# A change to a kernel

A Trainium2 kernel in raw Bass. Each change is traced through the code before it is run; then its result is given, and at the end why.

## The inputs

From the reference program:

~~~python
kernel_name = 'mk_xattn_seq_d4_seqx_r4_88f8f2'
~~~

The reference program's inputs, by name, type and shape:

~~~text
x: float32 [32, 128, 1024]
ctx_4096: float32 [32, 128, 1024]
mask_Bx1x4096_ff1: float32 [32, 1, 1024]
L0_xattn_W_in: float32 [384, 128]
L0_xattn_b_in: float32 [384]
L0_xattn_W_out: float32 [128, 128]
L0_xattn_b_out: float32 [128]
L1_xattn_Wq: float32 [1024, 1024]
L1_xattn_Aq: float32 [1024, 16]
L1_xattn_Bq: float32 [16, 1024]
L1_xattn_Wk: float32 [1024, 256]
L1_xattn_Ak: float32 [1024, 16]
L1_xattn_Bk: float32 [16, 256]
L1_xattn_Wv: float32 [1024, 256]
L1_xattn_Av: float32 [1024, 16]
L1_xattn_Bv: float32 [16, 256]
L1_xattn_Wo: float32 [1024, 1024]
L1_xattn_Ao: float32 [1024, 16]
L1_xattn_Bo: float32 [16, 1024]
L2_xattn_W_in: float32 [384, 128]
L2_xattn_b_in: float32 [384]
L2_xattn_W_out: float32 [128, 128]
L2_xattn_b_out: float32 [128]
L3_xattn_W1: float32 [6, 6]
L3_xattn_g1: float32 [6]
L3_xattn_b1: float32 [6]
L3_xattn_W2: float32 [3, 6]
L3_xattn_g2: float32 [3]
L3_xattn_b2: float32 [3]
L3_xattn_W3: float32 [1, 3]
L3_xattn_g3: float32 [1]
L3_xattn_b3: float32 [1]
~~~

## The kernel

This version passes the check below. Parts that the changes do not touch are left out, as marked.

~~~python
import numpy as np
import concourse.bass as bass
from concourse import mybir
from contextlib import ExitStack
B, C, T = 32, 128, 1024
H0, CHUNK = 8, 64
D0 = C // H0
NH, NKV = 32, 8
HD = T // NH
R = 16
LORA = 32.0 / 16.0
KNN = 30
EPS = 1e-5
NEG = -1.0e9
TINY = 1e-20
P = 128
NT = T // P
KC = T // P
ROUNDS = 4
PAIRS = NT * KNN
PIECES, PW = 5, PAIRS // 5
NOH = 3
GROUPS = 12
GROWS = 4 * KNN
OHROWS = GROWS // GROUPS
ROUNDER = 12582912.0
DVE_STEPS = 17
AHEAD = 4
def program(nc, x_in, ctx_in, mask_in, w_in, b_qkv, w_out, wq, wk, wv, wo, at, bq, bk, bv, bo,
            mlp_k, consts, out, NB=B):
    f32, u32, bf16 = mybir.dt.float32, mybir.dt.uint32, mybir.dt.bfloat16
    ALU, ACT, AX = mybir.AluOpType, mybir.ActivationFunctionType, mybir.AxisListType
    TOTAL = NB * PAIRS
# ... lines 34 to 40 stand in the diff
    NCH = COLS // CW
    PCH = PCOLS // CW
    stack = ExitStack()
    with stack:
        def sb(name, shape, dt=f32):
            return stack.enter_context(nc.sbuf_tensor(name, shape, dt))
        def sem(name):
            return stack.enter_context(nc.semaphore(name))
        table_dram = nc.dram_tensor("x3T_scratch", [NB, T, C], f32).ap()
# ... lines 50 to 56 stand in the diff
        Wq = arena[:, o:o + KC * T].rearrange("p (k n) -> p k n", k=KC); o += KC * T
        Wo = arena[:, o:o + KC * T].rearrange("p (k n) -> p k n", k=KC); o += KC * T
        Wk = arena[:, o:o + KC * 256].rearrange("p (k n) -> p k n", k=KC); o += KC * 256
        Wv = arena[:, o:o + KC * 256].rearrange("p (k n) -> p k n", k=KC); o += KC * 256
        tab_flat = arena[:, o:o + NT * C]
        o += NT * C
        xxrow = arena[:, o:o + T]; o += T
        SPARE = o
        o = 3 * B * PAIRS
        ctx = arena[:, o:o + T]
        X0 = arena[:, o + T:o + 2 * T]
        X1 = sb("X1", [P, T])
        VW = D0 + 1
        V2W = 64 * 2 * VW
        V1W = NKV * (HD + 1)
        reg = sb("reg", [P, 3 * T + V1W + V2W])
        q_sb, kT = reg[:, 0:T], reg[:, T:2 * T]
        hT_flat = reg[:, 2 * T:3 * T]
        hT = hT_flat.rearrange("p (k n) -> p k n", k=KC)
        tab = hT_flat.rearrange("p (t r) -> p t r", t=NT)
        q1 = kT
        V1 = reg[:, 3 * T:3 * T + V1W].rearrange("p (h d) -> p h d", d=HD + 1)
        V2 = reg[:, 3 * T + V1W:3 * T + V1W + V2W].rearrange("p (c e d) -> p c e d", e=2, d=VW)
        kexp = sb("kexp", [P, 2048])
        OT = sb("OT", [P, T])
        ctxT = sb("ctxT", [P, NT, P])
        S01 = sb("S01", [P, 2 * T])
        S = [S01[:, n * T:(n + 1) * T] for n in range(2)]
        ET = sb("ET", [P, T])
        two = lambda w: w.rearrange("p (a n) -> p a n", a=2)
# ... lines 87 to 89 left out
        roots_of = two(arena[:, SPARE:SPARE + 2 * PAIRS])
        sq_zy, factor = two(tab_flat[:, 0:2 * PAIRS]), two(tab_flat[:, 2 * PAIRS:4 * PAIRS])
        hyp, offset = sq_zy[:, 0, :], sq_zy[:, 1, :]
        pd01 = sb("pd01", [P, 2 * T])
        pd = [pd01[:, n * T:(n + 1) * T] for n in range(2)]
        gat = sb("gat", [P, 4 * T])
        OHW = OHROWS * 2 * P
        oh = [gat[:, :].bitcast(bf16)[:, n * OHW:(n + 1) * OHW] for n in range(NOH)]
        k1_plain = gat[:, 4 * T - 256:4 * T]
# ... lines 99 to 105 left out
        maskT = sb("maskT", [P, T])
# ... lines 107 to 116 left out
        on = [sb(f"on{n}", [P, 256]) for n in range(2)]
# ... lines 118 to 125 left out
        con = sb("con", [P, consts.shape[1]])
# ... lines 127 to 146 left out
        LROWS = [slice(64 * r, 64 * r + R) for r in range(2)]
        loraA = [reg[rows, 0:3072] for rows in LROWS]
        loraO = [kexp[rows, 0:1024] for rows in LROWS]
        loraB = [gat[rows, 0:2560] for rows in LROWS]
        def pb(name, n):
            return stack.enter_context(nc.psum_tensor(name, [P, 512 * n], f32))
        SC = [pb("SCA", 2), pb("SCB", 2)]
        TP = pb("TP", 2)
# ... lines 155 to 186 left out
            "own_saved", "rel_done", "sq_in", "atan_in", "sph_done", "crd_done"))
        rel_step, side_step, turn_step, div_in, div_done = (sem(n) for n in (
            "rel_step", "side_step", "turn_step", "div_in", "div_done"))
        part_ld = [sem(f"part_ld{q}") for q in range(PARTS)]
        mlp_ld, stat_in, stat_ps, tstd_done, coef_done, h3_st, att_ld, att_lin, att_in, att_exp = (sem(n) for n in (
            "mlp_ld", "stat_in", "stat_ps", "tstd_done", "coef_done", "h3_st", "att_ld", "att_lin", "att_in", "att_exp"))
        l1_ready, l1_seen, h1_lin, h1_done, l2_ready, h2_done, a2_lin, a2_done, l3_ready, l3_seen, h3_done = (
            sem(n) for n in ("l1_ready", "l1_seen", "h1_lin", "h1_done", "l2_ready", "h2_done", "a2_lin", "a2_done",
                             "l3_ready", "l3_seen", "h3_done"))
        lh_step, lh_done, attn_done, attT_ready, ba_done, bd_done, a_done = (sem(n) for n in (
            "lh_step", "lh_done", "attn_done", "attT_ready", "ba_done", "bd_done", "a_done"))
        chunk_ready, wt_done, fin_ready, out_done = (sem(n) for n in (
            "chunk_ready", "wt_done", "fin_ready", "out_done"))
        idl_ld, x3T_ld, x3_ld, out_st = ([sem(f"{w}{n}") for n in range(2)] for w in (
            "idl_ld", "x3T_ld", "x3_ld", "out_st"))
        chan = lambda rows, n, width: arena[0:rows, bass.ds(n * width, width)]
        hstat = reg[:, 0:2 * 6 * NCH].rearrange("p (j n) -> p j n", j=2)
        MK = kexp[:, 0:mlp_k.shape[1]]
        o = 0
        k1 = MK[0:GR, o:o + 5 * 2 * GR].rearrange("p (a n) -> p a n", a=5); o += 5 * 2 * GR
        k2 = MK[0:GR, o:o + 2 * GR].rearrange("p (h n) -> p h n", h=2); o += 2 * GR
        k3 = MK[0:GR, o:o + G]; o += G
        group_mean = MK[0:GR, o:o + GR]; o += GR
        all_mean = MK[0:G, o:o + P]; o += P
        g1, b1, g2, b2, g3, b3 = (MK[:, o + a:o + b] for a, b in ((0, 2), (2, 4), (4, 5), (5, 6), (6, 7), (7, 8)))
        L1w = ET[0:GR, 0:2 * GR]
        act2 = [S[0], S[1], pd[0]]
# ... lines 214 to 221 stand in the diff
        BD = [free[0:GROWS, n * UC * 64:(n + 1) * UC * 64].rearrange("r (h p j l) -> r h p j l", h=2, p=32, l=LV)
              for n in range(2)]
        WT = [w.rearrange("p (l c j) -> p l c j", l=LV, j=4) for w in (free[:, 8192:12288], reg[:, 0:4096])]
        X3D = [w.rearrange("p (l c) -> p l c", l=LV) for w in (free[:, 12288:14336], kexp[:, :])]
        A1 = [gat[0:GROWS, n * 2048:(n + 1) * 2048].rearrange("r (h p c) -> r h p c", h=2, p=16) for n in range(2)]
        BA = [w[0:GROWS, :].rearrange("r (c l) -> r c l", l=LV) for w in (S01, pd01)]
        ob = [X1[:, :], ET[:, :]]
        x3b = [ctx, X0]
        idl = [ctxT[:, :, :].rearrange("p t c -> p (t c)")[0:GROWS, n * 256:(n + 1) * 256] for n in range(2)]
        Ltmp = ctxT[:, :, :].rearrange("p t c -> p (t c)")[0:GROWS, 512:768]
        Lf = [maskT[0:GROWS, n * 256:(n + 1) * 256] for n in range(2)]
        Hf = [maskT[0:GROWS, 512 + n * 256:768 + n * 256] for n in range(2)]
        attn = [OT[:, n * PAIRS:(n + 1) * PAIRS].rearrange("p (t k) -> p t k", t=NT) for n in range(2)]
        attT = [TP[0:GROWS, n * 512:n * 512 + 256] for n in range(2)]
        FIN = [PD, MISC]
        hmv = small[:, 0:4].rearrange("p (j s) -> p j s", j=2)
        stat, mean, tstd, dev = (small[:, o:o + 2] for o in (4, 6, 8, 10))
        gain, shift = small[:, 12:16], small[:, 16:20]
        def roots(act, i):
            act.wait_ge(sq_in, i + 1)
            nc.scalar.activation(roots_of, roots_of, ACT.Sqrt)
            nc.scalar.activation(hyp, hyp, ACT.Sqrt)
            nc.scalar.activation(rel_x, rel_x, ACT.Abs).then_inc(sqrt_done, 1)
        def angles(act, i):
            act.wait_ge(atan_in, i + 1)
            nc.scalar.activation(sph[:, 1:3, :], sph[:, 1:3, :], ACT.Arctan).then_inc(atan_done, 1)
        BLK = stack.enter_context(nc.Block())
        waited = sem("waited")
        def settle(eng):
            eng.sem_inc(waited, 1)
        WCHUNKS = [(W, kc, w) for W, w in ((Wk, NKV * HD), (Wv, NKV * HD), (Wq, T), (Wo, T)) for kc in range(KC)]
        A_OF = [{id(Wq): a[:, 0:1024], id(Wk): a[:, 1024:2048], id(Wv): a[:, 2048:3072], id(Wo): o}
                for a, o in zip(loraA, loraO)]
        B_OF = [{id(Wq): b[:, 0:1024], id(Wk): b[:, 1024:1280], id(Wv): b[:, 1280:1536], id(Wo): b[:, 1536:2560]}
                for b in loraB]
        N_WLD = 16 * 6
        @BLK.sync
        def _(sp):
            for r in range(2):
                sp.dma_start(loraA[r].rearrange("r (n k) -> r n k", n=3), at[0:3, :, :].rearrange("n r k -> r n k"))\
                    .then_inc(lora_ld, 16)
                sp.dma_start(loraO[r], at[3, :, :]).then_inc(lora_ld, 16)
                for (lo, hi), d in (((0, 1024), bq), ((1024, 1280), bk), ((1280, 1536), bv), ((1536, 2560), bo)):
                    sp.dma_start(loraB[r][:, lo:hi], d).then_inc(lora_ld, 16)
            for n, (W, d) in enumerate(((Wk, wk), (Wv, wv), (Wq, wq), (Wo, wo))):
                sp.dma_start(W, d.rearrange("(k p) n -> p k n", p=P)).then_inc(w1_ld[n], 16)
            for n in range(2):
                sp.dma_start(WL[n][:, 0:384], w_in[n, :, :]).then_inc(w_ld, 16)
            sp.dma_start(WL[0][:, 384:512], w_out[0, :, :]).then_inc(w_ld, 16)
            sp.dma_start(WL[1][:, 384:512], w_out[1, :, :]).then_inc(w_ld, 16)
            sp.dma_start(bL[:, :, :], b_qkv).then_inc(w_ld, 16)
# ... lines 273 to 279 stand in the diff
                sp.dma_start(lo_dram, loT[:, :]).then_inc(lo_st, 16)
                sp.dma_start(idx_dram[b, :, :], idT[:, :]).then_inc(id_st, 16)
                sp.wait_ge(lo_st, i * 16 + 16)
                sp.wait_ge(id_st, i * 16 + 16)
                for n in range(GROUPS):
                    if n == NOH:
                        store_spherical(i - 1, spherical_of)
                    sp.wait_ge(nb_ready, i * GROUPS + n + 1)
                    sp.dma_start(oh[n % NOH], lo_dram[n * OHROWS:(n + 1) * OHROWS, :].rearrange("r c -> (r c)")
                                 .partition_broadcast(P)).then_inc(oh_ld[n % NOH], 16)
            def rounds(i):
                mrow = mask_in[i, :, :]
                halves = mrow.rearrange("a (c h k) -> a c h k", h=2, k=CHUNK)
                sp.wait_ge(bias_ready, i + 1)
                sp.wait_ge(res_done, i + 1)
                for h in range(2):
                    sp.dma_start(mb[96 + 3 * h:99 + 3 * h, :].rearrange("p (c k) -> p c k", k=CHUNK),
                                 halves[0, :, h, :].partition_broadcast(3)).then_inc(mask_ld, 16)
                sp.dma_start(maskT[:, :], mrow[0, :].partition_broadcast(P)).then_inc(mask_ld, 16)
                spread(i, (i + NB - 1) % NB, (i + NB - 3) % NB)
            with sp.Fori(0, NB // 2) as pair:
                for u in range(2):
                    rounds(pair * 2 + u)
            sp.wait_ge(pair_ready, 4 * NB)
            sp.wait_ge(sph_st, 16 * NB)
            load_part(sp, 0)
            sp.wait_ge(oproj_ready, 3 * NB)
            sp.dma_start(MK, mlp_k).then_inc(mlp_ld, 16)
            spread(NB, NB - 1, NB - 3)
            for q in range(1, PARTS - 1):
# ... lines 310 to 315 left out
            load_part(sp, PARTS - 1)
            for q in range(PARTS):
                sp.wait_ge(l3_seen, (q + 1) * PCH // 2)
                sp.dma_start(h3_dram[q, :, :, :, :].rearrange("f g p w -> (f g) (p w)"),
                             arena[0:G, q * PCOLS:(q + 1) * PCOLS]).then_inc(h3_st, 16)
                sp.wait_ge(h3_st, 16 * (q + 1))
                for f in range(PIECES):
                    sp.dma_start(att_part(q).rearrange("p (b f w) -> p b f w", f=PIECES, w=PW)[:, :, f, :],
# ... lines 324 to 341 left out
            with sp.Fori(0, NB // 2 - 1) as pair:
# ... lines 343 to 353 left out
        def _(pool):
# ... lines 355 to 394 left out
            def sides(i, part=None):
# ... lines 396 to 412 left out
                if part in (None, 2):
                    done(G_.tensor_scalar(flag, rel_x, 0.0, None, ALU.is_lt))
                    done(G_.tensor_tensor(flag, flag, factor[:, 1, :], ALU.mult))
                    done(G_.tensor_scalar(offset, rel_zy[:, 1, :], 0.0, -float(np.pi), ALU.is_lt, ALU.mult))
                    done(G_.tensor_scalar(offset, offset, 1.0, float(np.pi / 2), ALU.mult, ALU.add))
# ... lines 418 to 457 left out
            def consume(i, n):
# ... lines 459 to 468 left out
                pairs = slice(2 * n * OHROWS, 2 * (n + 1) * OHROWS)
# ... lines 470 to 551 left out
            with pool.Fori(0, NB // 2) as pair:
# ... lines 553 to 578 left out
            with pool.Fori(0, NB // 2) as pair:
# ... lines 580 to 582 left out
        def _(pe):
            mm = nc.tensor.matmul
            pe.wait_ge(lora_ld, 16 * 12)
            for n, (W, kc, w) in enumerate(WCHUNKS):
                if n >= 2:
                    pe.wait_ge(lora_done, n - 1)
                for c in range(0, w, 512):
                    r = c // 512 if w > 512 else n % 2
                    last = mm(SC[n % 2][:, c:min(c + 512, w)], A_OF[r][id(W)][:, kc * P:(kc + 1) * P],
# ... lines 592 to 594 left out
            for n in range(2):
                last = mm(MISC[:, n:n + 1], WL[n][:, 384:512], bL[:, n, 2:3], start=True, stop=True)
# ... lines 597 to 599 left out
            def norms(b, part, behind=None):
# ... lines 601 to 603 left out
                if part < 2:
                    last = mm(PD[0:96, :], ones96, X0[:, part * 512:(part + 1) * 512], start=True, stop=True)
                else:
                    for t in range(NT):
                        last = mm(PD[:, t:t + 1], X0[:, t * P:(t + 1) * P], negone, start=True, stop=True)
                last.then_inc(xx_ready, 1)
            def distance(b, t, h, behind=None):
# ... lines 611 to 616 left out
                mm(PD[:, :], ctx[:, t * P:(t + 1) * P], ctx[:, h * 512:(h + 1) * 512], start=True, stop=False)
                mm(PD[:, :], row_sel, xxs[:, h * 512:(h + 1) * 512], start=False, stop=True).then_inc(pd_ready, 1)
# ... lines 619 to 622 left out
            def split(i):
                pe.wait_ge(gather_ready, i + 1)
                pe.wait_ge(nb_used, i * GROUPS + 1)
                for n, w in enumerate((lof, idxf)):
                    flat = w[:, :, :].rearrange("p t k -> p (t k)")
                    for half in range(2):
                        last = nc.tensor.transpose(MISC[0:GROWS, n * 256 + half * P:n * 256 + (half + 1) * P],
                                                   flat[:, half * GROWS:(half + 1) * GROWS], ident)
                last.then_inc(split_ready, 1)
            def fill(i, n, place, ahead=0):
                pe.wait_ge(oh_done, i * GROUPS + n + 1)
                pe.wait_ge(nb_used, i * GROUPS + n + 1 - ahead)
                for kk in range(OHROWS):
                    for half in range(2):
                        o = (2 * kk + half) * 3 * NT
                        for part in range(3):
                            last = mm(place[:, o:o + 3 * NT], oh[n % NOH][:, kk * 256 + half * P:kk * 256 + (half + 1) * P],
# ... lines 640 to 651 left out
            def rounds(i):
                def keys(s):
# ... lines 654 to 657 left out
                    for h in range(2):
                        last = mm(SC[1][:, h * 512:(h + 1) * 512], WL[s][:, 128:256], ctx[:, h * 512:(h + 1) * 512],
                                  start=True, stop=True)
                    last.then_inc(k_ready, 1)
                def queries(s):
# ... lines 663 to 666 left out
                    for h in range(2):
                        last = mm(SC[0][:, h * 512:(h + 1) * 512], WL[s][:, 0:128], ctx[:, h * 512:(h + 1) * 512],
                                  start=True, stop=True)
                    last.then_inc(q_ready, 1)
                def chunk_values(s):
                    pe.wait_ge(*((proj_evac, i * 2 + 1) if s else (oproj_used, i + 1)))
                    own = WL[s][:, 256:384].rearrange("p (q e d) -> p q e d", e=2, d=D0)
                    for n in range(T // CHUNK):
                        for h in range(2):
                            last = mm(TP[64 * h:64 * h + 64, n * 64:(n + 1) * 64],
                                      ctx[:, n * CHUNK:(n + 1) * CHUNK], own[:, :, h, :], start=True, stop=True)
                    last.then_inc(v_ready, 1)
                def turn_context():
                    pe.wait_ge(v2_evac, i * 2 + 1)
                    for t in range(NT):
                        last = nc.tensor.transpose(TP[:, t * P:(t + 1) * P], ctx[:, t * P:(t + 1) * P], ident)
                    last.then_inc(ctxT_ready, 1)
                def turn_hidden():
                    pe.wait_ge(v2_evac, i * 2 + 2)
                    pe.wait_ge(xl_done, i * 2 + 2)
                    for kc in range(KC):
                        last = nc.tensor.transpose(TP[:, kc * P:(kc + 1) * P], X1[:, kc * P:(kc + 1) * P], ident)
                    last.then_inc(hT_ready, 1)
                def full_keys():
                    pe.wait_ge(ctxT_evac, i + 1)
                    pe.wait_ge(et_evac, i * 24 + 12)
                    for c in range(2):
                        for kc in range(KC):
                            last = mm(SC[1][:, c * P:(c + 1) * P], Wk[:, kc, c * P:(c + 1) * P], ctxT[:, kc, :],
                                      start=(kc == 0), stop=(kc == KC - 1))
                    last.then_inc(k_ready, 1)
                def full_values():
                    pe.wait_ge(ctxT_evac, i + 1)
                    pe.wait_ge(et_evac, i * 24 + 12)
                    for kc in range(KC):
                        last = mm(SC[1][:, 512:768], ctxT[:, kc, :], Wv[:, kc, :], start=(kc == 0), stop=(kc == KC - 1))
                    last.then_inc(v1_ready, 1)
                def query_pair(pair, behind):
                    pe.wait_ge(hT_evac, i + 1)
                    pe.wait_ge(*behind)
                    for c in (2 * pair, 2 * pair + 1):
                        for kc in range(KC):
                            last = mm(PD[:, c % 2 * P:(c % 2 + 1) * P], Wq[:, kc, c * P:(c + 1) * P],
                                      hT[:, kc, :], start=(kc == 0), stop=(kc == KC - 1))
                    last.then_inc(pair_ready, 1)
                def scores(s, g):
                    pe.wait_ge(et_evac, i * 24 + 8 * s + 2 * g + 2)
                    if s == 2:
# ... lines 715 to 717 left out
                        for b in range(2):
                            c = 2 * g + b
                            for half in range(2):
                                rows, o = slice(64 * half, 64 * half + 64), half * 512 + b * 256
                                last = mm(SC[g % 2][:, o:o + 256], q1[rows, c * P:(c + 1) * P],
                                          kexp[rows, (c // 4) * 256:(c // 4 + 1) * 256], start=True, stop=True)
# ... lines 724 to 734 left out
                    for half in range(2):
                        mm(SC[g % 2][:, half * 512:(half + 1) * 512], side[:, :],
                           bias.unsqueeze(2).broadcast_to([6, 2, 4, CHUNK]), start=True, stop=False)
                    wide = kexp[:, (g % 2) * T:(g % 2 + 1) * T].rearrange("p (h t) -> p h t", h=4)
                    for j in range(4):
                        for half in range(2):
                            k = j ^ half
                            c, o, rows = 4 * g + k, half * 512 + (j // 2) * 256, slice(64 * half, 64 * half + 64)
                            last = mm(SC[g % 2][64 * (k % 2):64 * (k % 2) + 64, o:o + 256],
                                      q_sb[rows, c * CHUNK:(c + 1) * CHUNK], wide[rows, :, k * CHUNK:(k + 1) * CHUNK],
# ... lines 745 to 747 left out
                def turn_probs(s, h):
                    pe.wait_ge(exp_done, i * 24 + 8 * s + h + 1)
                    for j in range(4):
                        o = h % 2 * 512 + j * P
                        last = nc.tensor.transpose(SC[h // 2 % 2][:, o:o + P], S[h // 2 % 2][:, o:o + P], ident)
                    last.then_inc(probsT_ready, 1)
                def weigh(s, h):
# ... lines 755 to 767 left out
                    for b in range(2):
                        if s == 2:
                            c = 2 * g + b
                            for j in (2 * bank, 2 * bank + 1):
                                o = bank * 512 + b * 256 + j % 2 * P
                                d = base + (4 * b + j) * (HD + 1)
                                last = mm(TP[:, d:d + HD + 1], ET[:, o:o + P],
                                          V1[:, c // 4 * 4 + j, :], start=True, stop=True)
                            continue
                        for pair in (2 * bank, 2 * bank + 1):
                            for half in range(2):
                                o = bank * 512 + b * 256 + pair % 2 * P + 64 * half
                                d = base + (4 * b + pair) * 2 * VW
                                last = mm(TP[64 * half:64 * half + 64, d:d + 2 * VW],
                                          ET[:, o:o + 64],
                                          V2[:, (4 * g + 2 * b + half) * 4 + pair, :, :].rearrange("p e d -> p (e d)"),
                                          start=True, stop=True)
                    last.then_inc(av_ready, 1)
                def outputs(n):
                    pe.wait_ge(norm_done, i * 12 + n + 1)
                    for b in range(2):
                        o = n % 2 * 512 + b * P
                        last = nc.tensor.transpose(TP[:, o:o + P], on[n % 2][:, b * P:(b + 1) * P], ident)
                    last.then_inc(ot_ready, 1)
                def project(s):
                    pe.wait_ge(ot_evac, i * 12 + 4 * s + 4)
                    for h in range(2):
                        last = mm(TP[:, h * 512:(h + 1) * 512], WL[s][:, 384:512], OT[:, h * 512:(h + 1) * 512],
                                  start=True, stop=True)
                    last.then_inc(oproj_ready, 1)
                def project_full(h):
                    pe.wait_ge(ot_evac, i * 12 + 12)
                    pe.wait_ge(et_evac, i * 24 + 26)
                    for c in range(KC):
                        last = mm(SC[0][:, h * 512:(h + 1) * 512], OT[:, c * P:(c + 1) * P],
# ... lines 803 to 910 left out
                distance(i, 7, 1, (pd_evac, i * 16 + 15))
                fill(i, 10, MISC)
                turn_probs(2, 5)
                turn_probs(2, 6)
                norms(i + 1, 0, (pd_evac, i * 16 + 16))
                turn_probs(2, 7)
                weigh(2, 4)
                weigh(2, 5)
                weigh(2, 6)
                weigh(2, 7)
                norms(i + 1, 1, (xx_evac, i * 3 + 4))
                fill(i, 11, MISC)
                outputs(10)
                outputs(11)
                norms(i + 1, 2, (xx_evac, i * 3 + 5))
                project_full(0)
                project_full(1)
                distance(i + 1, 0, 0, (xx_evac, i * 3 + 6))
                distance(i + 1, 0, 1, (pd_evac, i * 16 + 17))
            with pe.Fori(0, NB // 2) as pair:
                for u in range(2):
                    rounds(pair * 2 + u)
            pe.wait_ge(pd_evac, NB * 16 + 2)
            x3_half(NB, 0)
            x3_half(NB, 1, (tab_done, NB * 2 + 1))
            split(NB)
            pe.wait_ge(split_evac, NB + 1)
# ... lines 938 to 948 stand in the diff
                pe.wait_ge(l1_seen, n + 1)
                first_layer(n, n % 2)
            for n in range(PCH - AHEAD, GROUPS):
                fill(NB, n, (MISC, PD)[n % 2], 1)
            def second_layer(n, u):
# ... lines 954 to 961 stand in the diff
                    pe.wait_ge(stat_in, 2 * l + n + 1)
                    if l < 2:
                        w = 2 - l
                        mm(PD[0:GR, 0:w], group_mean, stat[0:GR, 0:w], start=True, stop=True).then_inc(stat_ps, 1)
                    else:
# ... lines 967 to 992 stand in the diff
                for u in range(PCH // 2):
                    n = i * (PCH // 2) + u
                    pe.wait_ge(a2_done, n + 1)
                    pe.wait_ge(h3_done, n + 1)
                    for h in range(2):
                        last = mm(SC[u % 2][0:G, h * CW:(h + 1) * CW], k3, act2[u % 3][0:GR, h * CW:(h + 1) * CW],
                                  start=True, stop=True)
                    last.then_inc(l3_ready, 1)
            norm_sums(2)
            def transposes(i, par):
                pe.wait_ge(attn_done, i + 1)
                pe.wait_ge(ba_done, i * 2 + 2)
                for half in range(2):
                    last = nc.tensor.transpose(attT[par][:, half * P:(half + 1) * P],
                                               attn[par][:, 4 * half:4 * half + 4, :].rearrange("p t k -> p (t k)"), ident)
                last.then_inc(attT_ready, 1)
            def chunk(i, c):
                v = c // 2
                pe.wait_ge(a_done, i * 8 + c + 17)
                if c % 2 == 0:
                    pe.wait_ge(bd_done, i * 4 + v + 5)
                pe.wait_ge(wt_done, i * 8 + c + 1)
                settle(pe)
                for p in range(16):
                    for h in range(2):
                        last = mm(SC[c % 2][64 * h:64 * h + 64, p * 64:(p + 1) * 64], A1[c % 2][:, h, p, :],
# ... lines 1019 to 1021 left out
            def final(i, par, k, half, piece):
                if piece == 0:
                    pe.wait_ge(wt_done, i * 8 + 4 * half + 6)
                    if half == 0:
# ... lines 1026 to 1028 left out
                for l in range(4 * piece, 4 * piece + 4):
                    for h in range(2):
                        last = mm(FIN[h][:, half * 256:(half + 1) * 256], X3D[par][64 * h:64 * h + 64, l, :],
                                  WT[half][64 * h:64 * h + 64, l, :, :].rearrange("p c j -> p (c j)"),
# ... lines 1033 to 1066 left out
            with pe.Fori(0, (NB - 4) // 4) as four:
# ... lines 1068 to 1072 left out
        def _(act):
# ... lines 1074 to 1107 left out
            def rounds(i):
                def key_evacuate(s):
# ... lines 1110 to 1112 left out
                    A(kT, SC[1][:, :], ACT.Identity, bias=bL[:, s, 1:2]).then_inc(k_evac, 1)
                    act.wait_ge(k_evac, i * 3 + 2 * s + 1)
                def query_evacuate(s):
# ... lines 1116 to 1118 left out
                    A(q_sb, SC[0][:, :], ACT.Identity, bias=bqs[:, s:s + 1], scale=0.25).then_inc(q_evac, 1)
                def value_evacuate(s):
                    act.wait_ge(v_ready, i * 2 + s + 1)
                    for h in range(2):
                        rows = slice(64 * h, 64 * h + 64)
                        last = A(V2[rows, :, h, 0:D0], TP[rows, :].rearrange("p (c d) -> p c d", d=D0), ACT.Copy)
                    last.then_inc(v2_evac, 1)
                def expand(s, g):
                    act.wait_ge(scores_ready, i * 24 + 1 + max(0, 8 * s + 2 * g - 2))
                    for h in range(4):
                        o = (g % 2) * T + h * 256
                        last = A(kexp[:, o:o + 256], kT[:, g * 256:(g + 1) * 256], ACT.Copy, scale=headmask[:, h:h + 1])
                    last.then_inc(kexp_done, 1)
                def context_evacuate():
# ... lines 1133 to 1135 left out
                    A(ctxT[:, :, :].rearrange("p t c -> p (t c)"), TP[:, :], ACT.Copy).then_inc(ctxT_evac, 1)
                def hidden_evacuate():
                    act.wait_ge(table_st, i * 16 + 16)
                    act.wait_ge(hT_ready, i + 1)
                    A(hT_flat, TP[:, :], ACT.Copy).then_inc(hT_evac, 1)
                def full_key_evacuate():
                    act.wait_ge(k_ready, i * 3 + 2)
                    A(k1_plain, SC[1][:, 0:256], ACT.Copy).then_inc(k_evac, 1)
                    act.wait_ge(k_evac, i * 3 + 2)
                def full_value_evacuate():
                    act.wait_ge(v1_ready, i + 1)
                    A(V1[:, :, 0:HD], SC[1][:, 512:768].rearrange("p (h d) -> p h d", d=HD), ACT.Copy).then_inc(v1_evac, 1)
# ... lines 1148 to 1158 left out
                def exponentials(s, h):
                    keys, g, half = (P if s == 2 else CHUNK), h // 2 % 2, h % 2
                    act.wait_ge(front_done, i * 12 + 4 * s + h // 2 + 1)
                    for r in range(half * 512 // keys, (half + 1) * 512 // keys):
                        last = A(S[g][:, r * keys:(r + 1) * keys], SC[g][:, r * keys:(r + 1) * keys],
                                 ACT.Exp, bias=mx[g][:, r:r + 1])
                    last.then_inc(exp_done, 1)
                def evict(s, h):
# ... lines 1167 to 1169 left out
                    A(ET[:, o:o + 512], SC[h // 2 % 2][:, o:o + 512], ACT.Copy).then_inc(et_evac, 1)
                def output(n):
                    act.wait_ge(ot_ready, i * 12 + n + 1)
                    A(OT[:, n % 4 * 256:(n % 4 + 1) * 256], TP[:, n % 2 * 512:n % 2 * 512 + 256],
# ... lines 1174 to 1189 left out
                def project_evacuate(s, y):
                    act.wait_ge(oproj_ready, i * 3 + s + 1)
                    A(y[:, :], TP[:, :], ACT.Identity, bias=bof[:, s:s + 1]).then_inc(proj_evac, 1)
# ... lines 1193 to 1341 left out
            with act.Fori(0, NB // 2) as pair:
# ... lines 1343 to 1354 left out
            act.sem_inc(h1_lin, 2)
            act.sem_inc(h3_done, 2)
            def norm_root(l, rows):
                act.wait_ge(stat_ps, 2 * l + 2)
                w = 2 if l == 0 else 1
                A(tstd[0:rows, 0:w], PD[0:rows, 0:w], ACT.Sqrt, bias=eps[0:rows, :]).then_inc(tstd_done, 1)
                act.wait_ge(coef_done, l + 2)
            norm_root(0, GR)
            with act.Fori(0, NCH // 2) as i:
                for u in range(2):
                    n = i * 2 + u
                    act.wait_ge(l1_ready, n + NCH + 1)
                    act.wait_ge(l2_ready, n + 1)
                    for h in range(2):
                        last = A(S[u][0:GR, h * CW:(h + 1) * CW], SC[u][0:GR, h * CW:(h + 1) * CW], ACT.Identity,
                                 scale=gain[0:GR, h:h + 1], bias=shift[0:GR, h:h + 1])
                    last.then_inc(h1_lin, 1)
            norm_root(1, GR)
            def second_norm(n, u):
                act.wait_ge(l3_ready, n + 1)
                settle(act)
                A(act2[u % 3][0:GR, :], chan(GR, n, 2 * CW), ACT.Identity,
                  scale=gain[0:GR, 2:3], bias=shift[0:GR, 2:3]).then_inc(a2_lin, 1)
            def logits(n, u):
                act.wait_ge(l3_ready, n + 4)
                settle(act)
                A(chan(G, n, 2 * CW), SC[u % 2][0:G, :], ACT.Copy).then_inc(h3_done, 1)
            def third_part(first, last):
                for u in range(PCH // 2):
                    if not last or u + 2 < PCH // 2:
# ... lines 1385 to 1388 left out
            if PARTS > 1:
                with act.Fori(0, PARTS - 1) as i:
                    third_part(i * (PCH // 2), False)
            third_part((PARTS - 1) * (PCH // 2), True)
            norm_root(2, P)
            act.wait_ge(att_ld, 16 * PIECES * PARTS)
            for q in range(PARTS):
# ... lines 1396 to 1399 left out
            for q in range(PARTS):
                exponentials(q)
            def blocks(i, v, part):
                half, w = v // 2, v % 2
                if part == 0:
                    act.wait_ge(ba_done, i * 2 + half + 5)
                    act.wait_ge(chunk_ready, i * 8 + 2 * v + 2)
                src = BA[half].rearrange("r (h p) l -> r h p l", h=2)[:, :, 32 * w:32 * w + 32, :]
                for j in (2 * part, 2 * part + 1):
                    last = A(BD[v % 2][:, :, :, j, :], src, ACT.Copy, scale=blockmask[0:GROWS, j:j + 1])
                if part:
                    last.then_inc(bd_done, 1)
            def columns(i, c):
                half = c // 4
                act.wait_ge(chunk_ready, i * 8 + c + 5)
                if c % 4 == 0:
                    act.wait_ge(fin_ready, i * 2 + half + 3)
                A(WT[half][:, :, c % 4 * 16:c % 4 * 16 + 16, :].rearrange("p l c j -> p l (c j)"),
                  SC[c % 2][:, :].rearrange("p (n l) -> p l n", l=LV), ACT.Copy).then_inc(wt_done, 1)
            def aggregate(i, last=False):
                for v in (1, 2):
                    blocks(i, v, 0)
                    blocks(i, v, 1)
                    columns(i, 2 * v - 2)
                    columns(i, 2 * v - 1)
                blocks(i, 3, 0)
                columns(i, 4)
                blocks(i, 3, 1)
                columns(i, 5)
                if not last:
                    blocks(i + 1, 0, 0)
                    blocks(i + 1, 0, 1)
# ... lines 1432 to 1435 left out
            blocks(0, 0, 0)
            blocks(0, 0, 1)
            with act.Fori(0, NB // 4 - 1) as four:
# ... lines 1439 to 1444 left out
        def _(dve):
# ... lines 1446 to 1453 left out
            for n, (W, kc, w) in enumerate(WCHUNKS):
# ... lines 1455 to 1457 left out
                V.scalar_tensor_tensor(W[:, kc, :], SC[n % 2][:, 0:w], LORA, W[:, kc, :],
# ... lines 1459 to 1474 left out
            def consume(i, n, place):
# ... lines 1476 to 1480 left out
                pairs = slice(2 * n * OHROWS, 2 * (n + 1) * OHROWS)
                V.tensor_tensor(prod[:, :, :, :],
                                place[:, 0:6 * OHROWS * NT].rearrange("p (k h c) -> p k h c", c=3, h=NT),
# ... lines 1484 to 1492 left out
            def rounds(i):
# ... lines 1494 to 1498 left out
                def search(t, lo, hi):
                    buf, found = pd[t % 2], search_step[t % 2]
                    for n in range(lo, hi):
# ... lines 1502 to 1524 left out
                def front(s, g):
                    keys = P if s == 2 else CHUNK
                    rows = T // keys
                    dve.wait_ge(scores_ready, i * 24 + 8 * s + 2 * g + 3)
                    V.reduce_max(mx[g % 2][:, 0:rows], SC[g % 2][:, :].rearrange("p (r k) -> p r k", k=keys), AX.X,
                                 negate=True).then_inc(front_done, 1)
                def normalise(n):
# ... lines 1532 to 1534 left out
                    rows = T // (CHUNK if n < 8 else P)
                    width = 256 // rows
                    got = TP[:, n % 2 * 512:n % 2 * 512 + rows * (width + 1)].rearrange("p (r d) -> p r d", d=width + 1)
                    step(V.reciprocal(sm[n % 2][:, 0:rows], got[:, :, width]))
                    V.tensor_tensor(on[n % 2][:, :].rearrange("p (r d) -> p r d", d=width), got[:, :, 0:width],
                                    sm[n % 2][:, 0:rows].unsqueeze(2).broadcast_to([P, rows, width]), ALU.mult)\
                        .then_inc(norm_done, 1)
                def full_residual():
# ... lines 1543 to 1545 left out
                    step(V.tensor_tensor(X0[:, :], SC[0][:, :], X1[:, :], ALU.add))
# ... lines 1547 to 1644 left out
            with dve.Fori(0, NB // 2) as pair:
# ... lines 1646 to 1653 left out
            dve.sem_inc(l1_seen, 2)
            dve.sem_inc(h2_done, 2)
            dve.wait_ge(mlp_ld, 16)
            V.tensor_tensor(L1w, k1[:, 0, :], k1[:, 1, :], ALU.add)
            step(V.tensor_tensor(k1[:, 2, :], k1[:, 2, :], k1[:, 3, :], ALU.add))
            step(V.tensor_tensor(k1[:, 2, :], k1[:, 2, :], k1[:, 4, :], ALU.add))
            step(V.scalar_tensor_tensor(L1w, k1[:, 2, :], -1.0 / 3.0, L1w, ALU.mult, ALU.add))
            dve.sem_inc(coef_done, 1)
            def stats(n, u):
                dve.wait_ge(l1_ready, n + 1)
                settle(dve)
                for h in range(2):
                    last = V.bn_stats(hstat[0:GR, h, bass.ds(n * 6, 6)], SC[u][0:GR, h * CW:(h + 1) * CW])
                last.then_inc(l1_seen, 1)
            def first_stats(lo, hi):
                with dve.Fori(lo, hi) as i:
# ... lines 1670 to 1674 left out
            for n in range(GROUPS):
# ... lines 1676 to 1680 left out
                if n + AHEAD < PCH:
                    stats(n + AHEAD, n % 2)
            for q in range(1, PARTS):
                first_stats(q * PCH // 2, (q + 1) * PCH // 2)
                if q == 1:
                    divide(NB + 1)
            def batch_norm(l, rows, out_rows, g, b):
                w, o = ((2, 0), (1, 2), (1, 3))[l]
                settle(dve)
                for j in range(w):
                    last = V.bn_aggr(hmv[0:rows, j, :], hstat[0:rows, j, :])
                step(last)
                step(V.tensor_copy(stat[0:rows, 0:w], hmv[0:rows, 0:w, 0]))
                dve.sem_inc(stat_in, 1)
                dve.wait_ge(stat_ps, 2 * l + 1)
                step(V.tensor_copy(mean[0:out_rows, 0:w], PD[0:out_rows, 0:w]))
                step(V.tensor_tensor(dev[0:rows, 0:w], hmv[0:rows, 0:w, 0], mean[0:rows, 0:w], ALU.subtract))
                step(V.tensor_tensor(dev[0:rows, 0:w], dev[0:rows, 0:w], dev[0:rows, 0:w], ALU.mult))
                step(V.tensor_tensor(stat[0:rows, 0:w], dev[0:rows, 0:w], hmv[0:rows, 0:w, 1], ALU.add))
# ... lines 1700 to 1704 left out
                step(V.tensor_tensor(dev[0:out_rows, 0:w], gain_l, mean[0:out_rows, 0:w], ALU.mult))
                step(V.tensor_tensor(shift_l, b[0:out_rows, :], dev[0:out_rows, 0:w], ALU.subtract))
                dve.sem_inc(coef_done, 1)
            dve.wait_ge(l1_seen, NCH + 2)
            batch_norm(0, GR, GR, g1, b1)
            def leaky(buf, n, lin, done):
                s = buf[0:GR, :]
                dve.wait_ge(lin, n)
                V.scalar_tensor_tensor(s, s, 0.2, s, ALU.mult, ALU.max).then_inc(done, 1)
            def second_stats(n, u):
                dve.wait_ge(l2_ready, n + 3)
                settle(dve)
                V.bn_stats(hstat[0:GR, 0, bass.ds(n * 6, 6)], TP[0:GR, u * CW:(u + 1) * CW])
                V.tensor_copy(chan(GR, n, CW), TP[0:GR, u * CW:(u + 1) * CW]).then_inc(h2_done, 1)
            leaky(S[0], 3, h1_lin, h1_done)
            with dve.Fori(0, NCH // 2 - 1) as i:
                for u in range(2):
                    leaky(S[1 - u], i * 2 + u + 4, h1_lin, h1_done)
                    second_stats(i * 2 + u, u)
            leaky(S[1], NCH + 2, h1_lin, h1_done)
            second_stats(NCH - 2, 0)
            second_stats(NCH - 1, 1)
            dve.wait_ge(h2_done, NCH + 2)
            batch_norm(1, GR, GR, g2, b2)
            def third_stats(n):
                dve.wait_ge(h3_done, n + 3)
                settle(dve)
                for h in range(2):
                    last = V.bn_stats(hstat[0:G, 0, bass.ds(n * 12 + h * 6, 6)], chan(G, n * 2 + h, CW))
                last.then_inc(l3_seen, 1)
            def third_part(first, last):
                for u in range(PCH // 2):
                    if not last or u + 2 < PCH // 2:
# ... lines 1738 to 1741 left out
            if PARTS > 1:
                with dve.Fori(0, PARTS - 1) as i:
                    third_part(i * (PCH // 2), False)
            third_part((PARTS - 1) * (PCH // 2), True)
            dve.wait_ge(l3_seen, NCH // 2)
            batch_norm(2, G, P, g3, b3)
            rows = GB * NT
            parts = [(att_part(q).rearrange("p (r k) -> p r k", k=KNN), att_mx[:, q * rows:(q + 1) * rows])
                     for q in range(PARTS)]
            def shifted(q):
                a, m = parts[q]
# ... lines 1753 to 1755 left out
                V.tensor_tensor(a, a, m.unsqueeze(2).broadcast_to([P, rows, KNN]), ALU.subtract).then_inc(att_in, 1)
            for q in range(PARTS):
                shifted(q)
            for q in range(PARTS):
                a, m = parts[q]
# ... lines 1761 to 1769 left out
            def weights(i, par, half):
                if half == 0:
                    dve.wait_ge(lh_done, i + 3)
                    dve.wait_ge(attT_ready, i + 3)
                dve.wait_ge(bd_done, i * 4 + 2 * half + 2)
                settle(dve)
                cols = slice(half * P, (half + 1) * P)
                for l in range(LV):
                    last = V.scalar_tensor_tensor(BA[half][:, :, l], Lf[par][:, cols], float(l), attT[par][:, cols],
                                                  ALU.is_equal, ALU.mult)
                last.then_inc(ba_done, 1)
            def onehots(i, par, c):
                half, part = c // 4, c % 4
                dve.wait_ge(chunk_ready, i * 8 + c + 3)
                settle(dve)
                low = Hf[par][:, half * P:(half + 1) * P].rearrange("r (h p) -> r h p", h=2)
# ... lines 1786 to 1789 left out
            def finish(i, par, k):
# ... lines 1791 to 1794 left out
                place = lambda w, h: w.rearrange("p (t h c) -> p t h c", h=2, c=64)[:, :, h, :]
                for h in range(2):
                    got = FIN[h][:, :].rearrange("p (a c j) -> p a j c", a=2, j=4)
                    sides = [place(w, h).rearrange("p (a j) c -> p a j c", a=2) for w in (ob[par], x3b[par])]
# ... lines 1799 to 1825 left out
            with dve.Fori(0, (NB - 4) // 4) as four:
                for u in range(4):
                    aggregate(four * 4 + 2 + u, u % 2, four * 2 + 1 + u // 2)
            aggregate(NB - 2, 0, NB // 2 - 1)
            aggregate(NB - 1, 1, NB // 2 - 1, last=True)
def constants():
    p = np.arange(P)
    c = np.zeros((P, 307), np.float32)
    c[:, 0:128] = np.eye(P)
    c[:, 128:130] = p[:, None] // 64 == np.arange(2)[None, :]
    c[:, 130:226] = 1.0
    c[:, 226] = p
    c[:, 227:231] = p[:, None] // KNN == np.arange(4)[None, :]
    c[:, 231:235] = p[:, None] // D0 % 4 == np.arange(4)[None, :]
    c[:, 235:237] = p[:, None] // HD % 2 == np.arange(2)[None, :]
    c[:, 237] = -1.0
    c[:, 238] = EPS
    c[:, 243:307] = np.arange(64)[None, :]
    rest = np.float32(NEG)
    for n in range(3):
        part = (rest.view(np.uint32) & np.uint32(0xFFFF0000)).view(np.float32)
        c[96 + n, 239] = c[99 + n, 239] = part
        rest = np.float32(rest - part)
        c[96 + n, 240] = c[99 + n, 241] = 1.0
        c[32 * n, 242] = 1.0
    assert rest == 0
    return c
# ... lines 1853 to 1869 stand in the diff
    parts += [np.full((P, 1), g(n)[0], np.float32) for n in ("g3", "b3")]
    return np.concatenate([np.pad(a, ((0, P - a.shape[0]), (0, 0))) for a in parts], axis=1)
def layout(d):
    g = lambda n: np.asarray(d[n])
    t = lambda a: np.ascontiguousarray(a)
    heads = np.arange(T).reshape(2, 4, NH // NKV, HD).transpose(0, 2, 1, 3).reshape(-1)
    bias = np.stack([np.concatenate([g(f"L{l}_xattn_b_in").reshape(3, C), g(f"L{l}_xattn_b_out").reshape(1, C)])
                     for l in (0, 2)])
    return {
        "x": t(g("x")), "ctx": t(g("ctx_4096")), "mask": t(g("mask_Bx1x4096_ff1")),
        "w_in": t(np.stack([g(f"L{l}_xattn_W_in").T for l in (0, 2)])),
        "b_qkv": t(bias.transpose(2, 0, 1)),
        "w_out": t(np.stack([g(f"L{l}_xattn_W_out").T for l in (0, 2)])),
        "wq": t(g("L1_xattn_Wq")[:, heads]), "wk": t(g("L1_xattn_Wk")), "wv": t(g("L1_xattn_Wv")), "wo": t(g("L1_xattn_Wo")[heads]),
        "at": t(np.stack([g(f"L1_xattn_A{n}").T for n in "qkv"] + [g("L1_xattn_Ao")[heads].T])),
        "bq": t(g("L1_xattn_Bq")[:, heads]), "bk": t(g("L1_xattn_Bk")), "bv": t(g("L1_xattn_Bv")), "bo": t(g("L1_xattn_Bo")),
        "mlp_k": mlp_layout(d),
        "consts": constants(),
    }
def kernel(**inputs):
    import concourse.bacc as bacc
    from concourse.bass_utils import run_bass_kernel_spmd
    nc = bacc.Bacc("TRN2", target_bir_lowering=False, num_devices=1)
    arrays = layout(inputs)
    aps = [nc.dram_tensor(f"in_{n}", a.shape, mybir.dt.from_np(a.dtype), kind="ExternalInput").ap()
           for n, a in arrays.items()]
    out = nc.dram_tensor("out", (B, C, T), mybir.dt.float32, kind="ExternalOutput").ap()
# ... lines 1897 to 1899 left out
~~~

## The check

Each version is built for the chip and then run in the instruction-level simulator with its race detector on. The run must end, and the outputs must be finite and agree with the reference within bounds. A version can fail by a data race, a semaphore race, a deadlock, NaN or inf, wrong values, a read of memory that it has not written, or a refusal by the build. The simulator fills memory that was never written with NaN and refuses most reads of bytes that still belong to an earlier tile.

## Change 1, to the kernel above

~~~diff
--- before.py
+++ after.py
@@ -34,7 +34,9 @@
     GB = min(8, NB)
     PARTS = NB // GB
     G = PIECES * GB
-    GR = 3 * G
+    GR = P
+    HALF = G // 2
+    HR = 3 * HALF
     PCOLS = P * PW
     COLS = PARTS * PCOLS
     CW = 512
@@ -50,7 +52,7 @@
         idx_dram = nc.dram_tensor("index_scratch", [NB, GROWS, 2 * P], f32).ap()
         lo_dram = nc.dram_tensor("low_scratch", [GROWS, 2 * P], bf16).ap()
         x3_dram = nc.dram_tensor("x3_scratch", [NB, P, T], f32).ap()
-        sph_dram = nc.dram_tensor("sph_scratch", [PARTS, 3, PIECES, GB, P, PW], f32).ap()
+        sph_dram = nc.dram_tensor("sph_scratch", [PARTS, 2, 3, PIECES, GB // 2, P, PW], f32).ap()
         h3_dram = nc.dram_tensor("logit_scratch", [PARTS, PIECES, GB, P, PW], f32).ap()
         arena = sb("arena", [P, 3 * B * PAIRS + 2 * T])
         o = 0
@@ -214,8 +216,9 @@
         att = arena[:, 0:TOTAL]
         att_part = lambda q: att[:, q * GB * PAIRS:(q + 1) * GB * PAIRS]
         def load_part(eng, q):
-            eng.dma_start(arena[0:GR, q * PCOLS:(q + 1) * PCOLS],
-                          sph_dram[q, :, :, :, :, :].rearrange("c f g p w -> (c f g) (p w)")).then_inc(part_ld[q], 16)
+            for a in range(2):
+                eng.dma_start(arena[64 * a:64 * a + HR, q * PCOLS:(q + 1) * PCOLS],
+                              sph_dram[q, a, :, :, :, :, :].rearrange("c f g p w -> (c f g) (p w)")).then_inc(part_ld[q], 16)
         LV, HV = 16, 64
         UC = 64
         free = arena[:, B * PAIRS:]
@@ -273,7 +276,7 @@
             sp.dma_start(con[:, :], consts).then_inc(w_ld, 16)
             def store_spherical(i, b):
                 sp.wait_ge(sph_done, i + 2)
-                sp.dma_start(sph_dram[b // GB, :, :, b % GB, :, :].rearrange("c f p w -> p (c f) w"),
+                sp.dma_start(sph_dram[b // GB, b % GB // (GB // 2), :, :, b % (GB // 2), :, :].rearrange("c f p w -> p (c f) w"),
                              sph[:, :, :].rearrange("p c (f w) -> p (c f) w", w=PW)).then_inc(sph_st, 16)
             def spread(i, b, spherical_of):
                 sp.wait_ge(split_evac, i + 1)
@@ -938,11 +941,13 @@
             pe.wait_ge(tab_done, NB * 2 + 2)
             def first_layer(n, u):
                 for h in range(2):
-                    last = mm(SC[u][0:GR, h * CW:(h + 1) * CW], L1w[:, h * GR:(h + 1) * GR], chan(GR, n, CW),
-                              start=True, stop=True)
+                    for a in range(2):
+                        rows, o = slice(64 * a, 64 * a + HR), 64 * a
+                        last = mm(SC[u][o:o + 64, h * CW:(h + 1) * CW], L1w[rows, h * GR + 64 * a:h * GR + 64 * a + 64],
+                                  arena[rows, n * CW:(n + 1) * CW], start=True, stop=True)
                 last.then_inc(l1_ready, 1)
             pe.wait_ge(coef_done, 1)
-            pe.wait_ge(part_ld[0], 16)
+            pe.wait_ge(part_ld[0], 32)
             for n in range(PCH):
                 if n >= AHEAD:
                     fill(NB, n - AHEAD, (MISC, PD)[(n - AHEAD) % 2], 1)
@@ -954,8 +959,10 @@
                 pe.wait_ge(h1_done, n + 1)
                 pe.wait_ge(h2_done, n + 1)
                 for h in range(2):
-                    last = mm(TP[0:GR, u * CW:(u + 1) * CW], k2[:, h, :], S[u][0:GR, h * CW:(h + 1) * CW],
-                              start=(h == 0), stop=(h == 1))
+                    for a in range(2):
+                        rows = slice(64 * a, 64 * a + HR)
+                        last = mm(TP[64 * a:64 * a + 64, u * CW:(u + 1) * CW], k2[rows, h, 64 * a:64 * a + 64],
+                                  S[u][rows, h * CW:(h + 1) * CW], start=(h == 0), stop=(h == 1))
                 last.then_inc(l2_ready, 1)
             def norm_sums(l):
                 for n in range(2):
@@ -967,26 +974,18 @@
                         mm(PD[:, 0:1], all_mean, stat[0:G, 0:1], start=True, stop=True).then_inc(stat_ps, 1)
             pe.sem_inc(l2_ready, 2)
             pe.sem_inc(l3_ready, 3)
-            def first_pass(lo, hi):
-                with pe.Fori(lo, hi) as i:
-                    for u in range(2):
-                        pe.wait_ge(l1_seen, i * 2 + u + 1)
-                        first_layer(i * 2 + u, u)
             for q in range(1, PARTS):
-                pe.wait_ge(part_ld[q], 16)
-                first_pass(q * PCH // 2, (q + 1) * PCH // 2)
+                pe.wait_ge(part_ld[q], 32)
+                for n in range(q * PCH, (q + 1) * PCH):
+                    pe.wait_ge(l1_seen, n + 1)
+                    first_layer(n, n % 2)
             norm_sums(0)
             pe.wait_ge(coef_done, 2)
             first_layer(0, 0)
-            with pe.Fori(0, NCH // 2 - 1) as i:
-                for u in range(2):
-                    n = i * 2 + u
-                    pe.wait_ge(h1_lin, n + 2)
-                    first_layer(n + 1, 1 - u)
-                    second_layer(n, u)
-            pe.wait_ge(h1_lin, NCH)
-            first_layer(NCH - 1, 1)
-            second_layer(NCH - 2, 0)
+            for n in range(NCH - 1):
+                pe.wait_ge(h1_lin, n + 2)
+                first_layer(n + 1, (n + 1) % 2)
+                second_layer(n, n % 2)
             second_layer(NCH - 1, 1)
             norm_sums(1)
             with pe.Fori(0, PARTS) as i:
@@ -1853,17 +1852,29 @@
 def mlp_layout(d):
     g = lambda n: np.asarray(d[f"L3_xattn_{n}"])
     groups = PIECES * min(8, np.asarray(d["x"]).shape[0])
-    def blocks(w):
-        k = np.zeros((w.shape[0], groups, w.shape[1], groups), w.dtype)
-        for n in range(groups):
-            k[:, n, :, n] = w
-        return k.reshape(w.shape[0] * groups, -1)
+    half = groups // 2
+    n = np.arange(groups)
+    place = lambda c: n % 8 // 4 * 64 + c * half + n // 8 * 4 + n % 4
+    def blocks(w, wide=True):
+        outs = w.shape[1]
+        k = np.zeros((P, (outs + 2) // 3 * P if wide else groups), w.dtype)
+        for c in range(3):
+            for o in range(outs):
+                k[place(c), o // 3 * P + place(o % 3) if wide else n] = w[c, o]
+        return k
+    def rep(v):
+        r = np.zeros((P, 1), v.dtype)
+        for c in range(3):
+            r[place(c), 0] = v[c]
+        return r
     w1, w2, w3 = g("W1"), g("W2"), g("W3")
-    rep = lambda v: np.repeat(v, groups)[:, None]
     parts = [blocks(w1[:, 0:3].T), blocks(w1[:, 3:6].T)]
     parts += [blocks(np.stack([w1[:, 3 + c]] * 3)) for c in range(3)]
-    parts += [blocks(w2[:, 0:3].T), blocks(w2[:, 3:6].T), blocks(w3.T)]
-    parts += [np.repeat(np.repeat(np.eye(3, dtype=np.float32), groups, 0), groups, 1) / np.float32(groups)]
+    parts += [blocks(w2[:, 0:3].T), blocks(w2[:, 3:6].T), blocks(w3.T, wide=False)]
+    mean = np.zeros((P, P), np.float32)
+    for c in range(3):
+        mean[np.ix_(place(c), place(c))] = np.float32(1.0) / np.float32(groups)
+    parts += [mean]
     full = np.zeros((P, P), np.float32)
     full[0:groups, :] = 1.0 / groups
     parts += [full] + [rep(v) for n in ("g1", "b1") for v in (g(n)[0:3], g(n)[3:6])] + [rep(g("g2")), rep(g("b2"))]
~~~

### Trace

1. The hunks, in order.
- Sizes: `GR` goes from 3*G = 120 to 128; `HALF` = 20 and `HR` = 60 are new.
- `sph_dram` gains an axis of 2 and its batch axis shrinks to `GB // 2` = 4.
- `load_part` becomes two DMAs, to partitions 0:60 and 64:124, each adding 16 to `part_ld[q]`.
- `store_spherical` indexes the new axis.
- `first_layer` issues two matmuls per bank of `SC[u]`, one per 64-row half.
- `second_layer` does the same in `TP`.
- Two `Fori` loops on PE become Python loops; the `first_pass` helper goes.
- `mlp_layout` places rows by `place(c)` and widens its blocks to 128 columns.

2. Sizes. With NB = 32: GB = 8, PARTS = 4, G = 40, PCOLS = 128*48 = 6144, COLS = 24576, NCH = 48, PCH = 12. The `MK` carving takes 5*256 = 1280, then 256, 40, 128, 128 and 8, which is 1840 columns. The host side gives five `blocks` of 256 (outs = 6, (6+2)//3 = 2), two of 128, one of 40, a mean of 128, `full` of 128, and 2+2+1+1+2 = 8 columns, also 1840. `kexp` has 2048 columns, so it fits. `blocks` already returns P rows, so the pad adds zero rows. `L1w` takes 256 columns of `ET`, which has 1024.

3. Does the DRAM layout agree with `place`? The load flattens (c f g) with sizes 3, 5, 4: row = c*20 + f*4 + g inside half a, then +64a. `place(c)` for n = f*8 + g8 gives (g8//4)*64 + c*20 + f*4 + g8%4. For n = 13 (f = 1, g8 = 5), c = 2: 64 + 40 + 4 + 1 = 109. The store puts b = 5 in a = 5 % 8 // 4 = 1 and g = 5 % 4 = 1, so it arrives at 64 + 2*20 + 1*4 + 1 = 109. They agree. For n = 39, c = 2: 64 + 40 + 16 + 3 = 123, the last loaded row. In the store, c's stride is five times f's, so `(c f)` still merges. Indices stay in range: a is 0 or 1, and b % 4 is 0 to 3.

4. Weights. In `k[place(c), o // 3 * P + place(o % 3) if wide else n] = w[c, o]`, the conditional covers the whole index. Input and output of one n share the same half, so cross-half blocks are zero and may be skipped. Slice `h * GR + 64 * a` is that half's outputs. For `k3`, all 128 rows contract and the columns are n = f*8+g, the order that `h3_dram`'s `(f g)` store expects. The mean matrix has 1/40 between all rows of one channel across both halves; `group_mean` is used as a full 128x128 operand, so the two halves do combine.

5. Rows 60:64 and 124:128: is anything uninitialised read? `load_part` does not write them. `first_layer` reads `arena[rows, ...]` with rows 0:60 and 64:124, and the weight rows match. Its outputs are 64 partitions wide, so columns 60:64 of each half have zero weights and the PSUM rows become 0. Then `stats`, the scaled copy into `S[u][0:GR]` and `leaky` all see zeros. `second_layer` again contracts 60 rows and writes 64. `second_stats` copies 128 rows of `TP` into `chan(GR, n, CW)`, so `second_norm` has written data to read. On those rows the variance is 0; the root takes `bias=eps`, so tstd is about 0.003, and padded g and b are 0. The exact gain lines are left out, but the divisor is nonzero. `act2` is therefore finite and times zero in `k3`. No NaN arises here.

6. `part_ld`: two DMAs add 32 and PE waits for 32 for q = 0 and for q = 1..3. Intermediate values such as 16 say nothing about which load has landed, but PE waits for the full total. Whether another engine waits on `part_ld` in omitted lines cannot be seen. The destinations are a subset of the previous columns and rows plus rows 120:124, and the old waits before `load_part` govern whole-column users such as `Wq`.

7. Unrolled loops. For q = 1: n = 12..23, waiting `l1_seen` >= n+1 and using `SC[n % 2]`. Old i = 6, u = 0 gives the same n = 12, wait 13, buffer 0. Since q*12 is even, parity holds to n = 47. In the second pass, n = 0 waits `h1_lin` >= 2, then `first_layer(1, 1)`, `second_layer(0, 0)`. n = 23 waits 25, then first 24 in buffer 0 and second 23 in buffer 1. n = 46 waits 48, then `first_layer(47, 1)`, `second_layer(46, 0)`, which were the removed epilogue lines. `second_layer(47, 1)` remains. One increment each of `l1_ready` and `l2_ready` per call remains, on the last matmul. TensorE matmuls complete in program order, so that increment also covers the a = 0 matmul.

8. Write-after-read in the arena: `second_stats(n)` overwrites chan n after `l2_ready` >= n+3, meaning `second_layer(n)` is done (2 are pre-added). `first_layer(n)` and `first_layer(n+1)` were issued earlier. Wider rows 120:128 travel in the same instructions and the same waits.

9. Accumulation in `second_layer`: h = 0 has start for a = 0 (quadrants 0, 1) and then for a = 1 (quadrants 2, 3) in one bank. Could the second start clear the first's bits? The Trainium skill's PSUM page puts the clear at bank x the quadrants written, so it does not. h = 1 then adds in each half.

10. Are two row tiles in one bank a conflict? a = 0 uses array rows 0:64 and PSUM partitions 0:64; a = 1 uses rows 64:128 and partitions 64:128, same bank, with no wait between them. The PSUM page quotes the vendor that different row tiles must not access one bank at the same time, while the measured collision is for one bank x quadrant, and each bank in each partition is a separate RAM. The older kernel keeps its 64-row tiles in separate banks: `scores` uses `half * 512` and `final` uses `FIN[h]`. Here the quadrants never meet: a = 0 always owns 0 and 1, a = 1 always 2 and 3, for h = 0 and h = 1 alike. At bank x quadrant granularity this closes. At whole-bank granularity it would be a bank conflict, and that is the residual risk.

11. Operand legality: starts 0 and 64 for both operands and outputs match tile positions (0,0) and (64,64); K = 60, M = 64, N = 512 fp32 fill one bank. `q_sb[rows]` with a 64-partition output already has this shape class.

12. Weighing. Layout, weights, counts, padding rows and loop trips agree. The riskiest new access is the a = 1 write `SC[u][o:o + 64, ...]` beside a = 0 in the same bank; `o = 64 * a` keeps it in other quadrants. An unseen waiter on `part_ld` is a lesser risk. The forecast is a pass, with a PSUM conflict report the main alternative.

Verdict before the run: it passes the check (chance of passing: 68 in 100).

### Result

The version passed the check. It also gave the right result on a Trainium2 chip.

## Why change 1 passed

A near version failed with a data race:

~~~text
PsumBankConflict: PSUM bank conflict (core 0): PE WRITE(TP) and the earlier PE WRITE(TP) both use PSUM bank 4, partitions 0-31, and nothing orders them: the earlier instruction is PE instruction #44071 and engine PE is only synchronized with PE instructions through #44066. PSUM collision: two Tensor Engine matmuls from different row tiles (stationary operands at SBUF partitions 0 and 64, tiling mode 64x64) write the same PSUM bank quadrant (partitions 0-63 and 0-63) without ordering. The PE array runs different row tiles of one tiling mode concurrently; on trn2 this is NRT error 1004 (PSUM_COLLISION) at 4 or more fp32 columns per matmul and silently wrong sums at 1-2 columns.
[cut]
~~~

From that version to this one:

~~~diff
--- before.py
+++ after.py
@@ -943,5 +943,5 @@
                 for h in range(2):
                     for a in range(2):
-                        rows, o = slice(64 * a, 64 * a + HR), 64 * (a ^ h)
+                        rows, o = slice(64 * a, 64 * a + HR), 64 * a
                         last = mm(SC[u][o:o + 64, h * CW:(h + 1) * CW], L1w[rows, h * GR + 64 * a:h * GR + 64 * a + 64],
                                   arena[rows, n * CW:(n + 1) * CW], start=True, stop=True)
@@ -961,5 +961,5 @@
                 for h in range(2):
                     for a in range(2):
-                        rows = slice(64 * (a ^ h), 64 * (a ^ h) + HR)
+                        rows = slice(64 * a, 64 * a + HR)
                         last = mm(TP[64 * a:64 * a + 64, u * CW:(u + 1) * CW], k2[rows, h, 64 * a:64 * a + 64],
                                   S[u][rows, h * CW:(h + 1) * CW], start=(h == 0), stop=(h == 1))
@@ -1856,10 +1856,10 @@
     n = np.arange(groups)
     place = lambda c: n % 8 // 4 * 64 + c * half + n // 8 * 4 + n % 4
-    def blocks(w, wide=True, swap=False):
+    def blocks(w, wide=True):
         outs = w.shape[1]
         k = np.zeros((P, (outs + 2) // 3 * P if wide else groups), w.dtype)
         for c in range(3):
             for o in range(outs):
-                k[(place(c) + 64 * swap) % P, o // 3 * P + place(o % 3) if wide else n] = w[c, o]
+                k[place(c), o // 3 * P + place(o % 3) if wide else n] = w[c, o]
         return k
     def rep(v):
@@ -1871,5 +1871,5 @@
     parts = [blocks(w1[:, 0:3].T), blocks(w1[:, 3:6].T)]
     parts += [blocks(np.stack([w1[:, 3 + c]] * 3)) for c in range(3)]
-    parts += [blocks(w2[:, 0:3].T), blocks(w2[:, 3:6].T, swap=True), blocks(w3.T, wide=False)]
+    parts += [blocks(w2[:, 0:3].T), blocks(w2[:, 3:6].T), blocks(w3.T, wide=False)]
     mean = np.zeros((P, P), np.float32)
     for c in range(3):
~~~

The place most exposed is `second_layer`, where each half accumulates over h = 0 and h = 1 into one `TP` bank. It holds because `rows = slice(64 * a, 64 * a + HR)` ties the array's row tile to the output `TP[64 * a:64 * a + 64, ...]`. Row tile 0 only ever writes partitions 0-63 and row tile 64 only 64-127, so the two tiles that the PE array may run concurrently never share a bank and quadrant, and both matmuls of one sum come from the same row tile.

The near version read `slice(64 * (a ^ h), 64 * (a ^ h) + HR)` with the output still at `64 * a`. For h = 1, a = 1 the operand starts at partition 0, for h = 0, a = 0 also at 0, yet h = 1, a = 0 starts at 64 and writes partitions 0-63 of the same bank. The message reports this for `TP`: stationary operands at partitions 0 and 64, both writing 0-63, unordered. The likely pair is (h = 0, a = 0) with (h = 1, a = 0). The rule, same bank and quadrant from different row tiles, comes from the message and the PSUM page's measurement. In `first_layer` the columns `h * CW:(h + 1) * CW` put h = 0 and h = 1 in different banks, and within a bank the near version's `64 * (a ^ h)` still gave the two row tiles different partitions, so it is not what the message names.

The trace in hindsight. The forecast was right. Step 10 decided it: "a = 0 always owns 0 and 1, a = 1 always 2 and 3", together with step 9 on the start flag's zero region. The chip run gave the right result, which settles step 10's doubt about two row tiles in one bank but different quadrants for this kernel, where the quoted vendor guide speaks of the bank as a whole. The pass also settles, for the check, the unseen waiter on `part_ld` in steps 6 and 12, and the left-out gain lines that step 5 leaned on.

To carry over. When a matmul is split into 64-row tiles that write one PSUM bank without a wait, list for each matmul the operand's start partition and the output's partitions, and check that no quadrant of a bank is written from two row tiles, accumulation steps included.
